# A change to a kernel

A Trainium2 kernel in Tile for eight cores. Each change is traced through the code before it is run; then its result is given, and at the end why.

## The inputs

From the reference program:

~~~python
kernel_name = 'mk_seq_postln_d1_jaxref_r4_4009cc'
~~~

The reference program's inputs, by name, type and shape, before any split over the cores:

~~~text
L0_attn_x: bfloat16 [2, 4096, 256]
L0_attn_sin: bfloat16 [1024, 16]
L0_attn_cos: bfloat16 [1024, 16]
L0_attn_decay: bfloat16 [16, 2, 1]
L0_attn_Wq: bfloat16 [256, 256]
L0_attn_Wv: bfloat16 [256, 256]
L0_attn_Wo: bfloat16 [256, 256]
L0_attn_Wg: bfloat16 [256, 256]
L0_attn_ln_g: bfloat16 [256]
L0_attn_ln_b: bfloat16 [256]
L0_ffn_gate_W: bfloat16 [256, 8]
L0_ffn_W1: bfloat16 [8, 256, 512]
L0_ffn_b1: bfloat16 [8, 512]
L0_ffn_W2: bfloat16 [8, 512, 256]
L0_ffn_b2: bfloat16 [8, 256]
~~~

## The kernel

This version passes the check below.

~~~python
import itertools
import numpy as np
import ml_dtypes
import concourse.bass as bass
import concourse.libnrt as libnrt
import concourse.replica_groups as rgroups
from concourse import mybir
F = mybir.dt.float32
B = mybir.dt.bfloat16
I32 = mybir.dt.int32
U32 = mybir.dt.uint32
ACT = mybir.ActivationFunctionType
ALU = mybir.AluOpType
AX = mybir.AxisListType
C = 56
CP = 64
CH = [2, 2, 2, 2]
EPS = 1e-5
_A = [("id", 128), ("hm", 32), ("bit", 7), ("one", 1), ("e8", 8)]
_B = [("dg", 128), ("off", 128), ("tri", 128), ("io", 64), ("id2", 128)]
def _offsets(spec):
    o, n = {}, 0
    for k, w in spec:
        o[k] = slice(n, n + w)
        n += w
    return o, n
def _tables():
    p = np.arange(128)
    v = {
        "id": np.eye(128),
        "hm": np.stack([(j * 8 + p // 16)[:, None] == np.arange(16)[None] for j in range(2)], 1).reshape(128, 32),
        "bit": np.stack([((127 - p) >> b) & 1 for b in range(7)], 1),
        "one": np.full((128, 1), 1.0 / 256),
        "e8": np.tile(np.arange(8), (128, 1)),
        "dg": np.eye(128) - 1.0 / 256,
        "off": np.full((128, 128), -1.0 / 256),
        "tri": p[:, None] < p[None, :],
        "io": np.tile(np.where(np.arange(64) < C, np.arange(64) + 1, 300), (128, 1)),
        "id2": 2 * np.eye(128),
    }
    return [np.concatenate([np.asarray(v[k], np.float32) for k, _ in s], 1).astype(ml_dtypes.bfloat16) for s in (_A, _B)]
def _carry_masks():
    m = np.zeros((8, 128, 3, 8), np.float32)
    for r in range(8):
        for k in range(3):
            s = r % 4 - 1 - k
            if s >= 0:
                m[r, :, k, (r // 4) * 4 + s] = 1.0
    return m.reshape(8, 128 * 24)
def _phys(arm, r):
    return libnrt.logical_to_physical_core_id(arm.logical - arm.logical % 8 + r, arm.node_id_4)
def _mask(arm, s, r):
    return rgroups.get_dma_mask_from_physical(_phys(arm, s), _phys(arm, r))
def input_shard_spec():
    return {"L0_attn_x": ("core_a", ("core_b", "hbm"), None)}
def kernel(tc, ins, outs):
    nc = tc.nc
    V, S, G, T = nc.vector, nc.scalar, nc.gpsimd, nc.tensor
    x = ins["L0_attn_x"]
    out = outs[0]
    pid = nc.gpsimd.partition_id()
    ta, tb = _tables()
    ca_d = nc.inline_tensor(ta)
    cb_d = nc.inline_tensor(tb)
    msk_d = nc.inline_tensor(_carry_masks())
    (oa, na), (ob_, nb_) = _offsets(_A), _offsets(_B)
    N8 = len(CH)
    with tc.sbuf_pool(name="sb", bufs=1) as sb, tc.sbuf_pool(name="wk", bufs=3) as wk, \
            tc.psum_pool(name="ps", bufs=2) as ps:
        eall = sb.tile([128, 8, 2], F, name="eall")
        every = sb.tile([128, 8, 8 * 256], B, name="every")
        xt = sb.tile([128, 8, 256], B, name="xt")
        csa = sb.tile([128, na], B, name="csa")
        csb = sb.tile([128, nb_], B, name="csb")
        K = {k: csa[:, s] for k, s in oa.items()}
        K.update({k: csb[:, s] for k, s in ob_.items()})
        dec = sb.tile([128, 32], B, name="dec")
        wr = {n: sb.tile([128, 2, 256], B, name="r" + n) for n in ("Wv", "Wq", "Wg", "Wo")}
        rows = sb.tile([36, 128], B, name="rows")
        gw = sb.tile([128, 2, 8], B, name="gw")
        b2r = sb.tile([64, 256], B, name="b2r")
        cmask = sb.tile([128, 3, 8], F, name="cmask")
        W1 = sb.tile([128, 8, 2, 512], B, name="W1")
        W2 = sb.tile([128, 8, 4, 256], B, name="W2")
        def wload(eng, n):
            eng.dma_start(wr[n][:], ins["L0_attn_" + n][:].rearrange("(k p) d -> p k d", p=128))
        nc.sync.dma_start(dec[:], ins["L0_attn_decay"][:].rearrange("h a b -> (h a b)").unsqueeze(0).to_broadcast([128, 32]))
        nc.scalar.dma_start(csa[:], ca_d[:])
        nc.sync.dma_start(xt[:, 0:4], x[0, 0:512, :].rearrange("(b p) d -> p b d", p=128))
        nc.scalar.dma_start(xt[:, 4:8], x[0, 512:1024, :].rearrange("(b p) d -> p b d", p=128))
        wload(nc.sync, "Wv")
        wload(nc.scalar, "Wq")
        wload(nc.sync, "Wg")
        nc.scalar.dma_start(csb[:], cb_d[:])
        wload(nc.sync, "Wo")
        nc.sync.dma_start(rows[0:32], ins["L0_ffn_b1"][:].rearrange("e (c p) -> (e c) p", p=128))
        nc.sync.dma_start(rows[32:34], ins["L0_attn_ln_g"][:].rearrange("(c p) -> c p", p=128))
        nc.sync.dma_start(rows[34:36], ins["L0_attn_ln_b"][:].rearrange("(c p) -> c p", p=128))
        nc.sync.dma_start(gw[:], ins["L0_ffn_gate_W"][:].rearrange("(k p) e -> p k e", p=128))
        ident = K["id"]
        E = mybir.EngineType
        sbt = lambda n, shp, dt=F: sb.tile(shp, dt, name=n)
        mh, warm, wz = sbt("mh", [128, 1]), sbt("warm", [128, 1]), sbt("wz", [128, 512], B)
        sq, fb, R, Q = sbt("sq", [128, 10, 16]), sbt("fb", [128, 7, 16]), sbt("R", [128, 4, 16]), sbt("Q", [128, 8, 16])
        Pb, zb = sbt("Pb", [128, 8, 16], B), sbt("zb", [128, 2, 16], B)
        lamc, lk, tmp16, eloc = sbt("lamc", [128, 2]), sbt("lk", [128, 2]), sbt("tmp16", [128, 2, 16]), sbt("eloc", [128, 2])
        tl, tk = sbt("tl", [128, 2, 16]), sbt("tk", [128, 2, 16])
        coef, cols, gb, nb1 = sbt("coef", [128, 2, 8]), sbt("cols", [128, 36]), sbt("gb", [128, 4]), sbt("nb1", [128, 32])
        WoG, WoB, Ig = (sbt(n, [128, 2, 264], B) for n in ("WoG", "WoB", "Ig"))
        ones, gsn, e8 = sbt("ones", [128, 128], B), sbt("gsn", [128, 8]), sbt("e8", [128, 8])
        xT = sbt("xT", [128, 2, 1024], B)
        wT = {n: sbt("t" + n, [128, 2, 256], B) for n in ("Wv", "Wq", "Wg")}
        most = sbt("most", [128, 1])
        mall = sbt("mall", [128, 8, 1])
        every2 = nc.dram_tensor("every2", [N8, 8, 128, 512], B)
        one1, cnt = sbt("one1", [128, 1], B), sbt("cnt", [1, 64])
        st = sbt("st", [128, 2, 1024])
        carry = sbt("carry", [128, 2])
        hTs = [sbt("hT%d" % i, [128, 4, 2, CP], B) for i in range(8)]
        hm = K["hm"].rearrange("p (j h) -> p j h", j=2)
        bits = K["bit"].unsqueeze(2).to_broadcast([128, 7, 16])
        lam0 = dec[:].rearrange("p (h a) -> p h a", a=2)[:, :, 1]
        def bank(tag, shp, dt=F):
            return ps.tile(shp, dt, name=tag, bufs=3 if tag == "fa" else 1 if tag == "po" else 2)
        def rsq(o, v, shp):
            V.tensor_scalar(o, v, EPS, None, ALU.add)
            G.tensor_tensor(o, o, mh[:].to_broadcast(shp), ALU.pow)
        def cp(eng, dst, src):
            if eng is S:
                S.copy(dst, src)
            else:
                eng.tensor_copy(dst, src)
        def transposes(dst, srcs, eng, tag):
            p = bank(tag, [128, 4, 128], B)
            for i, s_ in enumerate(srcs):
                T.transpose(p[:, i], s_, ident)
            cp(eng, dst, p[:, 0:len(srcs)])
        def wtrans(n, eng, tag):
            transposes(wT[n][:].rearrange("p k (c q) -> p k c q", q=128).rearrange("p k c q -> p (k c) q"),
                       [wr[n][:, c, k * 128:k * 128 + 128] for k in range(2) for c in range(2)], eng, tag)
        def transposes2(b0, eng, tag):
            p = bank(tag, [128, 2, 2, 128], B)
            for k in range(2):
                for b in range(2):
                    T.transpose(p[:, k, b], xt[:, b0 + b, k * 128:k * 128 + 128], ident)
            cp(eng, xT[:, :, b0 * 128:b0 * 128 + 256], p[:].rearrange("p k b q -> p k (b q)"))
        with tc.collective(replica_groups=[list(range(8))], shared_outs=[eall[:], every[:], mall[:], every2[:]], sems=8) as cc:
          with tc.manual_schedule(engines={E.PE, E.DVE, E.Activation, E.Pool, E.SP}):
            V.memset(wz[:], 0.0)
            G.memset(warm[:], 0.0)
            S.activation(warm[:], warm[:], ACT.Tanh)
            pw = bank("ph", [128, 512])
            for _ in range(8):
                T.matmul(pw[:], wz[:, 0:128], wz[:], start=True, stop=True)
            G.memset(b2r[:], 0.0)
            G.dma_start(cmask[:].rearrange("p a b -> p (a b)"), msk_d[bass.ds(pid, 1), :].rearrange("o (p c) -> (o p) c", p=128))
            for b in range(2):
                nc.sync.dma_start(b2r[b * 32:b * 32 + 8], ins["L0_ffn_b2"][:])
            G.memset(mh[:], -0.5)
            G.memset(ones[:], -1.0)
            G.memset(one1[:], 1.0)
            G.memset(most[:], 0.0)
            G.memset(Ig[:], 0.0)
            for h in hTs:
                G.memset(h[:, :, :, C:], 0.0)
            V.tensor_tensor(sq[:, 1], lam0, lam0, ALU.mult)
            V.tensor_copy(sq[:, 0], lam0)
            V.memset(Q[:, 7], 1.0)
            for b in range(1, 4):
                V.tensor_tensor(sq[:, b + 1], sq[:, b], sq[:, b], ALU.mult)
            V.scalar_tensor_tensor(fb[:, 0:4], sq[:, 0:4], 1.0, bits[:, 0:4], ALU.subtract, ALU.mult)
            V.tensor_tensor(sq[:, 5], sq[:, 4], sq[:, 4], ALU.mult)
            V.tensor_scalar(fb[:, 0:4], fb[:, 0:4], 1.0, None, ALU.add)
            V.tensor_tensor(sq[:, 6], sq[:, 5], sq[:, 5], ALU.mult)
            V.tensor_tensor(R[:, 0:2], fb[:, 0:2], fb[:, 2:4], ALU.mult)
            V.tensor_tensor(sq[:, 7], sq[:, 6], sq[:, 6], ALU.mult)
            V.scalar_tensor_tensor(fb[:, 4:7], sq[:, 4:7], 1.0, bits[:, 4:7], ALU.subtract, ALU.mult)
            V.tensor_tensor(sq[:, 8], sq[:, 7], sq[:, 7], ALU.mult)
            V.tensor_copy(Q[:, 6], sq[:, 7])
            V.tensor_scalar(fb[:, 4:7], fb[:, 4:7], 1.0, None, ALU.add)
            V.tensor_tensor(sq[:, 9], sq[:, 8], sq[:, 8], ALU.mult)
            V.tensor_tensor(Q[:, 4:6], Q[:, 6:8], sq[:, 8].unsqueeze(1).to_broadcast([128, 2, 16]), ALU.mult)
            V.tensor_tensor(R[:, 0:2], R[:, 0:2], fb[:, 4:6], ALU.mult)
            V.tensor_tensor(R[:, 2], R[:, 0], fb[:, 6], ALU.mult)
            V.tensor_tensor(Q[:, 0:4], Q[:, 4:8], sq[:, 9].unsqueeze(1).to_broadcast([128, 4, 16]), ALU.mult)
            V.tensor_tensor(R[:, 3], R[:, 1], R[:, 2], ALU.mult)
            V.tensor_tensor(tl[:], hm, sq[:, 0].unsqueeze(1).to_broadcast([128, 2, 16]), ALU.mult)
            V.tensor_tensor(Pb[:], Q[:], R[:, 3].unsqueeze(1).to_broadcast([128, 8, 16]), ALU.mult)
            transposes2(0, S, "py")
            wtrans("Wv", S, "ph")
            zp = bank("fa", [128, 2, 16])
            for k in range(2):
                for j in range(8):
                    T.matmul(zp[:, k], xt[:, j, k * 128:k * 128 + 128], Pb[:, j], start=j == 0, stop=j == 7)
            V.tensor_copy(zb[:], zp[:])
            wtrans("Wq", S, "py")
            ep = bank("fa", [128, 2, 16])
            for j in range(2):
                for k in range(2):
                    T.matmul(ep[:, j], wT["Wv"][:, k, j * 128:j * 128 + 128], zb[:, k], start=k == 0, stop=k == 1)
            V.tensor_tensor(tmp16[:], ep[:], hm, ALU.mult)
            V.tensor_reduce(eloc[:], tmp16[:], AX.X, ALU.add)
            inc = cc.remote_dma_broadcast_einops(eall[:], eloc[:], remote_sem=cc.sems[0], repeat="R p f -> S p R f")
            cc.wait_inc(cc.sems[0], inc, acquire=[eall[:]])
            wtrans("Wg", S, "ph")
            pc = bank("py", [128, 4, 128], B)
            T.transpose(pc[:, 0, 0:36], rows[:], ident[0:36, 0:36])
            po = bank("ph", [128, 4, 128], B)
            for k in range(2):
                for c in range(2):
                    T.transpose(po[:, k * 2 + c], wr["Wo"][:, c, k * 128:k * 128 + 128], ident)
            V.tensor_reduce(lamc[:], tl[:], AX.X, ALU.add)
            V.tensor_tensor(tk[:], hm, sq[:, 9].unsqueeze(1).to_broadcast([128, 2, 16]), ALU.mult)
            V.tensor_copy(cols[:], pc[:, 0, 0:36])
            V.tensor_reduce(lk[:], tk[:], AX.X, ALU.add)
            V.tensor_scalar(gb[:], cols[:, 32:36], 0.5, None, ALU.mult)
            V.tensor_tensor(lk[:], lk[:], lk[:], ALU.mult)
            for j in range(2):
                V.scalar_tensor_tensor(coef[:, j], cmask[:, 2], lk[:, j:j + 1], cmask[:, 1], ALU.mult, ALU.add)
            for j in range(2):
                V.scalar_tensor_tensor(coef[:, j], coef[:, j], lk[:, j:j + 1], cmask[:, 0], ALU.mult, ALU.add)
            pg = bank("py", [128, 2, 8])
            for k in range(2):
                for c in range(2):
                    T.matmul(pg[:, k], wr["Wo"][:, c, k * 128:k * 128 + 128], gw[:, c], start=c == 0, stop=c == 1)
            def fold(w, o):
                for k in range(2):
                    sc = gb[:, o + k:o + k + 1]
                    S.activation(w[:, k, 0:256], po[:, 2 * k:2 * k + 2].rearrange("p a b -> p (a b)"), ACT.Copy, scale=sc)
                    S.activation(w[:, k, 256:264], pg[:, k], ACT.Copy, scale=sc)
            for k in range(2):
                G.tensor_copy(Ig[:, k, k * 128:k * 128 + 128], ident)
                G.tensor_copy(Ig[:, k, 256:264], gw[:, k])
            G.tensor_scalar(nb1[:], cols[:, 0:32], -1.0, None, ALU.mult)
            G.tensor_copy(e8[:], K["e8"])
            for e, h in enumerate(hTs):
                G.tensor_copy(h[:, :, :, C], cols[:, e * 4:e * 4 + 4].unsqueeze(2).to_broadcast([128, 4, 2]))
            D = [dict() for _ in CH]
            first = [sum(CH[:i]) for i in range(N8)]
            def recv_carry():
                ct = sb.tile([128, 2, 8], F, name="ct")
                V.tensor_tensor(ct[:], eall[:].rearrange("p r j -> p j r"), coef[:], ALU.mult)
                V.tensor_reduce(carry[:], ct[:], AX.X, ALU.add)
                V.tensor_copy(W1[:, 0, 0, 0:2], eall[:, 0])
                for e in range(0, 8, 2):
                    for k in range(2):
                        nc.sync.dma_start(W1[:, e:e + 2, k], ins["L0_ffn_W1"][e:e + 2, k * 128:k * 128 + 128, :].rearrange("e p h -> p e h"))
                    nc.sync.dma_start(W2[:, e:e + 2], ins["L0_ffn_W2"][e:e + 2].rearrange("e (c p) d -> p e c d", p=128))
            def pre(ci):
                d = D[ci]
                NB, b0 = CH[ci], first[ci]
                n = NB * 128
                ts = slice(b0 * 128, b0 * 128 + n)
                tg = ("fa", "ph", "py", "fa")[ci]
                if ci:
                    transposes2(b0, S, tg)
                    yield
                pgt = bank(tg, [128, 2, n])
                for j in range(2):
                    for k in range(2):
                        T.matmul(pgt[:, j], wT["Wg"][:, k, j * 128:j * 128 + 128], xT[:, k, ts], start=k == 0, stop=k == 1)
                g2 = sb.tile([128, 2, n], B, name="g2_%d" % ci)
                th = wk.tile([128, 2, n], B, name="th", bufs=2)
                S.activation(th[:], pgt[:], ACT.Tanh, scale=0.5)
                d["g2"] = g2
                d["cx"] = cx = sb.tile([128, NB, 264], F, name="cx_%d" % ci)
                yield
                V.scalar_tensor_tensor(g2[:], th[:], 1.0, pgt[:], ALU.add, ALU.mult)
                yield
                for b in range(NB):
                    pb = bank(tg, [128, 264])
                    for j in range(2):
                        T.matmul(pb[:], xT[:, j, (b0 + b) * 128:(b0 + b) * 128 + 128], Ig[:, j], start=j == 0, stop=False)
                    for j in range(2):
                        T.matmul(pb[:], g2[:, j, b * 128:b * 128 + 128], WoB[:, j], start=False, stop=j == 1)
                    S.copy(cx[:, b], pb[:])
                    yield
            def front(ci):
                d = D[ci]
                NB, b0 = CH[ci], first[ci]
                n = NB * 128
                ts = slice(b0 * 128, b0 * 128 + n)
                g2, cx = d["g2"], d["cx"]
                def proj(w):
                    p = ps.tile([128, 2, n], F, name="fa", bufs=3)
                    for j in range(2):
                        for k in range(2):
                            T.matmul(p[:, j], wT[w][:, k, j * 128:j * 128 + 128], xT[:, k, ts], start=k == 0, stop=k == 1)
                    return p
                y = wk.tile([128, 2, n], B, name="y", bufs=2)
                z1 = wk.tile([128, 2, n], B, name="z1", bufs=2)
                sy = wk.tile([128, 2, n], B, name="sy", bufs=2)
                pv = proj("Wv")
                for j in range(2):
                    ini = carry[:, j:j + 1] if ci == 0 else st[:, j, b0 * 128 - 1:b0 * 128]
                    V.tensor_tensor_scan(st[:, j, ts], lamc[:, j:j + 1].to_broadcast([128, n]), pv[:, j], ini, ALU.mult, ALU.add)
                yield
                pq = proj("Wq")
                V.tensor_tensor(y[:], pq[:], st[:, :, ts], ALU.mult)
                yield
                pcn = ps.tile([128, 2, n], F, name="fa", bufs=3)
                for j in range(2):
                    for k in range(2):
                        T.matmul(pcn[:, j], K["dg"] if k == j else K["off"], y[:, k], start=k == 0, stop=k == 1)
                S.activation(sy[:], pcn[:], ACT.Square)
                V.tensor_tensor(z1[:], pcn[:], g2[:], ALU.mult)
                yield
                pst = ps.tile([128, NB], F, name="fa", bufs=3)
                for b in range(NB):
                    for j in range(2):
                        T.matmul(pst[:, b:b + 1], sy[:, j, b * 128:b * 128 + 128], K["one"], start=j == 0, stop=j == 1)
                ry = wk.tile([128, NB], F, name="ry")
                rsq(ry[:], pst[:], [128, NB])
                pas = []
                for b in range(NB):
                    pa = ps.tile([128, 264], F, name="fa", bufs=3)
                    for j in range(2):
                        T.matmul(pa[:], z1[:, j, b * 128:b * 128 + 128], WoG[:, j], start=j == 0, stop=j == 1)
                    pas.append(pa)
                yield
                r = wk.tile([128, NB, 264], F, name="r", bufs=2)
                mv = wk.tile([128, NB, 2], F, name="mv")
                lg = wk.tile([128, NB, 8], F, name="lg")
                bst = wk.tile([128, NB, V.BN_STATS_DIM], F, name="bst")
                for b in range(NB):
                    V.scalar_tensor_tensor(r[:, b], pas[b][:], ry[:, b:b + 1], cx[:, b], ALU.mult, ALU.add)
                for b in range(NB):
                    V.bn_stats(bst[:, b], r[:, b, 0:256])
                for b in range(NB):
                    V.bn_aggr(mv[:, b], bst[:, b])
                for b in range(NB):
                    V.scalar_tensor_tensor(lg[:, b], gsn[:], mv[:, b, 0:1], r[:, b, 256:264], ALU.mult, ALU.add)
                r1 = wk.tile([128, NB], F, name="r1")
                rsq(r1[:], mv[:, :, 1], [128, NB])
                m8 = wk.tile([128, NB, 8], F, name="m8")
                i8 = wk.tile([128, NB, 8], U32, name="i8")
                for b in range(NB):
                    V.max(m8[:, b], lg[:, b])
                for b in range(NB):
                    V.max_index(i8[:, b], m8[:, b], lg[:, b])
                ix = wk.tile([128, NB, 2], F, name="ix")
                V.tensor_copy(ix[:], i8[:, :, 0:2])
                M = wk.tile([128, NB, 2, 8], F, name="M")
                V.tensor_tensor(M[:], e8[:].unsqueeze(1).unsqueeze(1).to_broadcast([128, NB, 2, 8]),
                                ix[:].unsqueeze(3).to_broadcast([128, NB, 2, 8]), ALU.is_equal)
                mk = wk.tile([128, NB, 8], B, name="mk")
                V.tensor_tensor(mk[:], M[:, :, 0], M[:, :, 1], ALU.add)
                yield
                prk2 = ps.tile([128, 2, NB, 8], F, name="fa", bufs=3)
                prk = prk2[:, 0]
                T.matmul(prk.rearrange("p a b -> p (a b)"), K["tri"], mk[:].rearrange("p a b -> p (a b)"), start=True, stop=True)
                T.matmul(prk2[0:1, 1].rearrange("p a b -> p (a b)"), one1[:], mk[:].rearrange("p a b -> p (a b)"), start=True, stop=True)
                rkb = wk.tile([128, NB, 8], B, name="rkb")
                V.scalar_tensor_tensor(rkb[:], prk, 1.0, mk[:], ALU.add, ALU.mult)
                S.copy(cnt[:, b0 * 8:(b0 + NB) * 8], prk2[0:1, 1].rearrange("p a b -> p (a b)"))
                nm = wk.tile([128, NB], F, name="nm")
                V.scalar_tensor_tensor(nm[:], mv[:, :, 0], -1.0, r1[:], ALU.mult, ALU.mult)
                x1 = wk.tile([128, NB, 256], B, name="x1", bufs=4)
                for b in range(NB):
                    S.activation(x1[:, b], r[:, b, 0:256], ACT.Identity, bias=nm[:, b:b + 1], scale=r1[:, b:b + 1])
                io = K["io"].unsqueeze(1).to_broadcast([128, 8, CP])
                Sds = []
                for b in range(NB):
                    Sd = wk.tile([128, 8, CP], B, name="Sd")
                    V.tensor_tensor(Sd[:], io, rkb[:, b].unsqueeze(2).to_broadcast([128, 8, CP]), ALU.is_equal)
                    Sds.append(Sd)
                Sw = wk.tile([128, NB, 8, CP], B, name="Sw", bufs=4)
                XS = [wk.tile([128, 8, NB, C], B, name="XS%d" % k) for k in range(2)]
                ST = wk.tile([128, NB, 4, 128], B, name="ST", bufs=4)
                d.update(x1=x1, XS=XS, ST=ST)
                yield
                for b in range(NB):
                    Sd = Sds[b]
                    for k in range(2):
                        px = ps.tile([128, 8, C], F, name="fa", bufs=3)
                        T.matmul(px[:], x1[:, b, k * 128:k * 128 + 128], Sd[:, :, 0:C], start=True, stop=True)
                        cp(S if k else V, XS[k][:, :, b], px[:])
                    yield
                bc8 = lambda a: a.unsqueeze(2).to_broadcast([128, NB, 8])
                d8 = wk.tile([128, NB, 8], F, name="d8")
                V.tensor_tensor(d8[:], m8[:], m8[:, :, 0:1].to_broadcast([128, NB, 8]), ALU.subtract)
                V.tensor_tensor(d8[:], d8[:], bc8(r1[:]), ALU.mult)
                ex = wk.tile([128, NB, 8], F, name="ex")
                S.activation(ex[:], d8[:], ACT.Exp)
                Z = wk.tile([128, NB], F, name="Z")
                V.tensor_reduce(Z[:], ex[:], AX.X, ALU.add)
                den = wk.tile([128, NB], F, name="den")
                V.scalar_tensor_tensor(den[:], Z[:], 1e-8, ex[:, :, 0], ALU.mult, ALU.add)
                V.tensor_tensor(den[:], den[:], ex[:, :, 1], ALU.add)
                V.reciprocal(den[:], den[:])
                w12 = wk.tile([128, NB, 2], F, name="w12")
                V.tensor_tensor(w12[:], ex[:, :, 0:2], den[:].unsqueeze(2).to_broadcast([128, NB, 2]), ALU.mult)
                V.tensor_tensor(M[:], M[:], w12[:].unsqueeze(3).to_broadcast([128, NB, 2, 8]), ALU.mult)
                cw = wk.tile([128, NB, 8], F, name="cw")
                V.tensor_tensor(cw[:], M[:, :, 0], M[:, :, 1], ALU.add)
                for b in range(NB):
                    G.tensor_tensor(Sw[:, b], Sds[b][:], cw[:, b].unsqueeze(2).to_broadcast([128, 8, CP]), ALU.mult)
                G.tensor_copy(Sw[:, :, :, C], cw[:])
                cwb = wk.tile([128, NB, 32], B, name="cwb", bufs=4)
                G.memset(cwb[:], 0.0)
                G.tensor_copy(cwb[:, :, 0:8], cw[:])
                co = wk.tile([128, NB, 8], B, name="co", bufs=4)
                G.tensor_scalar(co[:], rkb[:], float(C), None, ALU.is_gt)
                G.tensor_tensor(co[:], co[:], cw[:], ALU.mult)
                d.update(Sw=Sw, cwb=cwb, co=co)
                yield
            def scatter(ci):
                d, NB = D[ci], CH[ci]
                ST, Sw, cwb = d["ST"], d["Sw"], d["cwb"]
                for b in range(NB):
                    transposes(ST[:, b], [Sw[:, b, 2 * q:2 * q + 2].rearrange("p a b -> p (a b)") for q in range(4)], S, "fa")
                    yield
                pct = ps.tile([32 * NB, 128], B, name="fa", bufs=3)
                T.transpose(pct[:], cwb[:].rearrange("p a b -> p (a b)"), ident)
                d["cwT"] = wk.tile([32 * NB, 128], B, name="cwT", bufs=4)
                S.copy(d["cwT"][:], pct[:])
                yield
            def first_layer(ci, e):
                d, NB = D[ci], CH[ci]
                if e == 0:
                    d["ye"] = wk.tile([128, 4, NB, 256], B, name="ye", bufs=4)
                w = NB * C
                ph = ps.tile([128, 4, w], F, name="ph")
                for c in range(4):
                    for k in range(2):
                        T.matmul(ph[:, c], W1[:, e, k, c * 128:c * 128 + 128], d["XS"][k][:, e].rearrange("p a b -> p (a b)"), start=k == 0, stop=k == 1)
                V.tensor_tensor(hTs[e][:, :, 0:NB, 0:C], ph[:].rearrange("p c (b s) -> p c b s", s=C),
                                nb1[:, e * 4:e * 4 + 4].unsqueeze(2).unsqueeze(3).to_broadcast([128, 4, NB, C]), ALU.max)
            def second_layer(ci, q, blocks, eng):
                d = D[ci]
                n = len(blocks)
                py = ps.tile([128, n, 256], F, name="py")
                for b in blocks:
                    for c in range(4):
                        for i in range(2):
                            T.matmul(py[i * 64:i * 64 + 64, b - blocks[0]], hTs[2 * q + i][:, c, b], W2[:, 2 * q + i, c], start=c == 0, stop=c == 3)
                cp(eng, d["ye"][:, q, blocks[0]:blocks[0] + n], py[:])
            def combine(ci, blocks, tag, dst=None):
                d = D[ci]
                n, g0 = len(blocks), first[ci] + blocks[0]
                last = n < CH[ci]
                if dst is not None:
                    ob = dst
                elif ci < 2:
                    ob = wk.tile([128, n, 256], B, name="ob")[:]
                    d["ob"] = ob
                else:
                    ob = every[:, 0, g0 * 256:(g0 + n) * 256].rearrange("p (b d) -> p b d", d=256)
                mv2 = wk.tile([128, n, 2], F, name="mv2")
                po2 = bank(tag, [128, n, 256])
                for k, b in enumerate(blocks):
                    T.matmul(po2[:, k], K["id2"], d["x1"][:, b], start=True, stop=False)
                    T.matmul(po2[:, k], d["cwT"][b * 32:b * 32 + 32], b2r[b * 32:b * 32 + 32], start=False, stop=False)
                    for q in range(4):
                        T.matmul(po2[:, k], d["ST"][:, b, q], d["ye"][:, q, b], start=False, stop=q == 3)
                    bst = wk.tile([128, V.BN_STATS_DIM], F, name="bst2")
                    V.bn_stats(bst[:], po2[:, k])
                    V.bn_aggr(mv2[:, k], bst[:])
                    yield
                r2 = wk.tile([128, n], F, name="r2")
                rsq(r2[:], mv2[:, :, 1], [128, n])
                yield
                if last:
                    V.tensor_scalar(ob[:, 0, :], po2[:, 0], mv2[:, 0, 0:1], r2[:, 0:1], ALU.subtract, ALU.mult)
                else:
                    nm2 = wk.tile([128, n], F, name="nm2")
                    V.scalar_tensor_tensor(nm2[:], mv2[:, :, 0], -1.0, r2[:], ALU.mult, ALU.mult)
                    for k in range(n):
                        S.activation(ob[:, k, :], po2[:, k], ACT.Identity, bias=nm2[:, k:k + 1], scale=r2[:, k:k + 1])
                yield
            def store(g0, n):
                for a_ in range(2):
                    dst = out[a_].rearrange("(r b p) d -> p r b d", r=4, p=128)
                    src = every[:, a_ * 4:a_ * 4 + 4].rearrange("p r (b d) -> p r b d", d=256)
                    for b in range(g0, g0 + n):
                        nc.sync.dma_start(dst[:, :, b], src[:, :, b])
            sems = iter(cc.sems[1:])
            def send(ci, blocks):
                d = D[ci]
                n, g0 = len(blocks), first[ci] + blocks[0]
                cs = slice(g0 * 256, (g0 + n) * 256)
                sem = next(sems)
                if ci < 2:
                    inc = cc.remote_dma_broadcast_einops(every[:, :, cs], d["ob"].rearrange("p a b -> p (a b)"), remote_sem=sem, repeat="R p f -> S p R f")
                    cc.wait_inc(sem, inc, acquire=[every[:, :, cs]])
                    store(g0, n)
                    return
                for arm in tc.SwitchCoreId([E.Pool, E.SP], n=128):
                    rk_ = arm.logical % 8
                    if rk_:
                        a = libnrt.CoreAddress.from_physical(_phys(arm, 0))
                        cc.remote_dma(every[:, rk_, cs], every[:, 0, cs], remote_sem=sem,
                                      pid=a.pnc, routing_id=a.rid, dma_engine_mask=_mask(arm, rk_, 0))
                    else:
                        cc.wait_entry_barrier(synchronizes=[])
                        tot = sum(bin(_mask(arm, s, 0)).count("1") for s in range(1, 8))
                        cc.wait_inc(sem, tot, acquire=[every[:, :, cs]])
                        store(g0, n)
            def tell():
                V.tensor_reduce(most[0:1], cnt[:], AX.X, ALU.max)
                sem = next(sems)
                inc = cc.remote_dma_broadcast_einops(mall[:], most[:], remote_sem=sem, repeat="R p f -> S p R f")
                cc.wait_inc(sem, inc, acquire=[mall[:]])
                full = sbt("full", [1, 1], I32)
                V.tensor_reduce(full[:], mall[0:1].rearrange("p r f -> p (r f)"), AX.X, ALU.max)
                return full
            def spill(cis):
                one = lambda nm, shp, dt=B: wk.tile(shp, dt, name=nm, bufs=1)
                xo, coT, row, ho, aT = (one(nm, [128, n_, 4, 128]) for nm, n_ in (("xo", 2), ("coT", 1), ("row", 1), ("ho", 4), ("aT", 2)))
                pair = [(D[ci], b) for ci in cis for b in range(CH[ci])]
                px = [bank("py", [128, 4, 128], B) for _ in range(2)]
                pc_ = bank("ph", [128, 4, 128], B)
                for n_, (d, b) in enumerate(pair):
                    for k in range(2):
                        T.transpose(px[k][:, n_], d["x1"][:, b, k * 128:k * 128 + 128], ident)
                    T.transpose(pc_[0:8, n_], d["co"][:, b], ident)
                for k in range(2):
                    V.tensor_copy(xo[:, k], px[k][:])
                V.tensor_copy(coT[0:8, 0], pc_[0:8])
                acc = [bank("fa", [128, 4, 128]) for _ in range(2)]
                for e in range(8):
                    pw_ = bank("fa", [128, 4, 128])
                    T.matmul(pw_[:], ident[0:8, e:e + 1].to_broadcast([8, 128]), coT[0:8, 0], start=True, stop=True)
                    V.tensor_copy(row[:, 0], pw_[:])
                    for c in range(4):
                        ph_ = bank("ph", [128, 4, 128])
                        for k in range(2):
                            T.matmul(ph_[:], W1[:, e, k, c * 128:c * 128 + 128], xo[:, k], start=k == 0, stop=k == 1)
                        V.scalar_tensor_tensor(ho[:, c], ph_[:], nb1[:, e * 4 + c:e * 4 + c + 1], row[:, 0], ALU.max, ALU.mult)
                    for c in range(4):
                        for k in range(2):
                            T.matmul(acc[k][:], W2[:, e, c, k * 128:k * 128 + 128], ho[:, c], start=e == 0 and c == 0, stop=e == 7 and c == 3)
                for k in range(2):
                    V.tensor_copy(aT[:, k], acc[k][:])
                for n_, (d, b) in enumerate(pair):
                    pb_ = bank("py", [128, 2, 128], B)
                    for k in range(2):
                        T.transpose(pb_[:, k], aT[:, k, n_], ident)
                    x1b = d["x1"][:, b]
                    V.scalar_tensor_tensor(x1b, pb_[:].rearrange("p a b -> p (a b)"), 0.5, x1b, ALU.mult, ALU.add)
            def step(g, n=1):
                for _ in range(n):
                    if next(g, g) is g:
                        return False
                return True
            def drain(g):
                while step(g):
                    pass
            pres = [pre(i) for i in range(N8)]
            fronts = [front(i) for i in range(N8)]
            step(pres[0])
            fold(WoB, 2)
            fold(WoG, 0)
            pe = bank("py", [128, 8])
            for k in range(2):
                T.matmul(pe[:], ones[:], gw[:, k], start=k == 0, stop=k == 1)
            V.tensor_copy(gsn[:], pe[:])
            recv_carry()
            step(fronts[0])
            step(fronts[0])
            step(pres[0])
            step(pres[1])
            step(pres[1])
            step(fronts[0])
            step(pres[0], 2)
            step(fronts[0])
            step(pres[1], 2)
            step(pres[2], 2)
            step(fronts[0])
            step(pres[1])
            step(fronts[0])
            step(fronts[0], 2)
            step(fronts[0])
          if True:
            drain(fronts[0])
            scat = [scatter(i) for i in range(N8)]
            both = [0, 1]
            todo = []
            lag = None
            fill = itertools.chain(pres[1], fronts[1], pres[2], scat[0], fronts[2], pres[3], scat[1], fronts[3], scat[2], scat[3])
            def work():
                if todo:
                    if isinstance(todo[0], tuple):
                        send(*todo.pop(0))
                    elif not step(todo[0]):
                        todo.pop(0)
                        work()
            for ci in range(N8):
                drain(pres[ci])
                drain(fronts[ci])
                for q in range(4):
                    for i in range(2):
                        first_layer(ci, 2 * q + i)
                        step(fill, 3)
                        if ci == N8 - 1:
                            work()
                    if lag:
                        second_layer(*lag, both if lag[0] < N8 - 1 else [0], S)
                        if lag[1] == 3:
                            drain(scat[lag[0]])
                            todo += [combine(lag[0], both, "po"), (lag[0], both)]
                    lag = (ci, q)
                    step(fill, 3)
                    work()
            for t in todo:
                send(*t) if isinstance(t, tuple) else drain(t)
            z = N8 - 1
            full = tell()
            second_layer(z, 3, [0], S)
            drain(scat[z])
            c0, c1 = combine(z, [0], "fa"), combine(z, [1], "fa")
            for q in range(4):
                second_layer(z, q, [1], V if q % 2 else S)
                step(c0)
            send(z, [0])
            drain(c1)
            send(z, [1])
            full = nc.values_load(full[:], min_val=0, max_val=128)
            with tc.If(full > C, preferred_fallthrough_block=True):
                spill([0, 1])
                spill([2, 3])
                sem, inc = next(sems), 0
                for ci in range(N8):
                    ob = wk.tile([128, 2, 256], B, name="ob")
                    drain(combine(ci, both, "po", ob[:]))
                    inc += cc.remote_dma_broadcast_einops(every2[ci], ob[:].rearrange("p a b -> p (a b)"), remote_sem=sem, repeat="R p f -> S R p f")
                cc.wait_inc(sem, inc, acquire=[every2[:]])
                for ci in range(N8):
                    for r_ in range(8):
                        t0 = (r_ % 4) * 1024 + ci * 256
                        nc.sync.dma_start(out[r_ // 4, t0:t0 + 256, :].rearrange("(b p) d -> p b d", p=128), every2[ci, r_].rearrange("p (b d) -> p b d", d=256))
~~~

## The check

Each version is built for the chip and then run in the instruction-level simulator with its race detector on. The run must end, and the outputs must be finite and agree with the reference within bounds. A version can fail by a data race, a semaphore race, a deadlock, NaN or inf, wrong values, a read of memory that it has not written, or a refusal by the build. The simulator fills memory that was never written with NaN and refuses most reads of bytes that still belong to an earlier tile. Tile gives a tile its slot at its first write; tiles of one tag take their slots in the order in which the code first writes them, while other ready work may be reordered; a deadlock over slots is found when the kernel is built. The race detector takes semaphore waits and drains, with what follows from them, as order. Queue order serves between TensorE's matmuls and transposes, except in the row-tile case below; on another engine it does not order a compute instruction's write after an earlier compute instruction's read, whatever the distance. It also counts as data races, when nothing orders them, two engines on one PSUM bank and 32-partition quadrant, reads included; two matmuls from different row tiles of one tiling mode into one bank and quadrant; and two Pool instructions in which different Q7 cores both read or both write the same 16 partitions, the cores being counted from each operand's start partition. A wait on an engine's compute instruction covers its earlier compute instructions. Most reads of SBUF or PSUM bytes last written under another tensor's name are refused, padding included.

## Change 1, to the kernel above

~~~diff
--- before.py
+++ after.py
@@ -121,7 +121,7 @@
         bits = K["bit"].unsqueeze(2).to_broadcast([128, 7, 16])
         lam0 = dec[:].rearrange("p (h a) -> p h a", a=2)[:, :, 1]
         def bank(tag, shp, dt=F):
-            return ps.tile(shp, dt, name=tag, bufs=3 if tag == "fa" else 1 if tag == "po" else 2)
+            return ps.tile(shp, dt, name=tag, bufs=1 if tag in ("po", "fb") else 2)
         def rsq(o, v, shp):
             V.tensor_scalar(o, v, EPS, None, ALU.add)
             G.tensor_tensor(o, o, mh[:].to_broadcast(shp), ALU.pow)
@@ -268,7 +268,7 @@
                 V.scalar_tensor_tensor(g2[:], th[:], 1.0, pgt[:], ALU.add, ALU.mult)
                 yield
                 for b in range(NB):
-                    pb = bank(tg, [128, 264])
+                    pb = bank("fa" if ci > 1 else tg, [128, 264])
                     for j in range(2):
                         T.matmul(pb[:], xT[:, j, (b0 + b) * 128:(b0 + b) * 128 + 128], Ig[:, j], start=j == 0, stop=False)
                     for j in range(2):
@@ -282,7 +282,7 @@
                 ts = slice(b0 * 128, b0 * 128 + n)
                 g2, cx = d["g2"], d["cx"]
                 def proj(w):
-                    p = ps.tile([128, 2, n], F, name="fa", bufs=3)
+                    p = ps.tile([128, 2, n], F, name="fa", bufs=2)
                     for j in range(2):
                         for k in range(2):
                             T.matmul(p[:, j], wT[w][:, k, j * 128:j * 128 + 128], xT[:, k, ts], start=k == 0, stop=k == 1)
@@ -298,14 +298,14 @@
                 pq = proj("Wq")
                 V.tensor_tensor(y[:], pq[:], st[:, :, ts], ALU.mult)
                 yield
-                pcn = ps.tile([128, 2, n], F, name="fa", bufs=3)
+                pcn = ps.tile([128, 2, n], F, name="fa", bufs=2)
                 for j in range(2):
                     for k in range(2):
                         T.matmul(pcn[:, j], K["dg"] if k == j else K["off"], y[:, k], start=k == 0, stop=k == 1)
                 S.activation(sy[:], pcn[:], ACT.Square)
                 V.tensor_tensor(z1[:], pcn[:], g2[:], ALU.mult)
                 yield
-                pst = ps.tile([128, NB], F, name="fa", bufs=3)
+                pst = ps.tile([128, NB], F, name="fa", bufs=2)
                 for b in range(NB):
                     for j in range(2):
                         T.matmul(pst[:, b:b + 1], sy[:, j, b * 128:b * 128 + 128], K["one"], start=j == 0, stop=j == 1)
@@ -313,12 +313,12 @@
                 rsq(ry[:], pst[:], [128, NB])
                 pas = []
                 for b in range(NB):
-                    pa = ps.tile([128, 264], F, name="fa", bufs=3)
+                    pa = ps.tile([128, 264], F, name="fa", bufs=2)
                     for j in range(2):
                         T.matmul(pa[:], z1[:, j, b * 128:b * 128 + 128], WoG[:, j], start=j == 0, stop=j == 1)
                     pas.append(pa)
                 yield
-                r = wk.tile([128, NB, 264], F, name="r", bufs=2)
+                r = wk.tile([128, NB, 264], F, name="r", bufs=3)
                 mv = wk.tile([128, NB, 2], F, name="mv")
                 lg = wk.tile([128, NB, 8], F, name="lg")
                 bst = wk.tile([128, NB, V.BN_STATS_DIM], F, name="bst")
@@ -332,6 +332,7 @@
                     V.scalar_tensor_tensor(lg[:, b], gsn[:], mv[:, b, 0:1], r[:, b, 256:264], ALU.mult, ALU.add)
                 r1 = wk.tile([128, NB], F, name="r1")
                 rsq(r1[:], mv[:, :, 1], [128, NB])
+                yield
                 m8 = wk.tile([128, NB, 8], F, name="m8")
                 i8 = wk.tile([128, NB, 8], U32, name="i8")
                 for b in range(NB):
@@ -346,7 +347,7 @@
                 mk = wk.tile([128, NB, 8], B, name="mk")
                 V.tensor_tensor(mk[:], M[:, :, 0], M[:, :, 1], ALU.add)
                 yield
-                prk2 = ps.tile([128, 2, NB, 8], F, name="fa", bufs=3)
+                prk2 = bank("fb", [128, 2, NB, 8])
                 prk = prk2[:, 0]
                 T.matmul(prk.rearrange("p a b -> p (a b)"), K["tri"], mk[:].rearrange("p a b -> p (a b)"), start=True, stop=True)
                 T.matmul(prk2[0:1, 1].rearrange("p a b -> p (a b)"), one1[:], mk[:].rearrange("p a b -> p (a b)"), start=True, stop=True)
@@ -372,7 +373,7 @@
                 for b in range(NB):
                     Sd = Sds[b]
                     for k in range(2):
-                        px = ps.tile([128, 8, C], F, name="fa", bufs=3)
+                        px = bank("fb" if ci else ("ph", "py", "fa", "fb")[2 * b + k], [128, 8, C])
                         T.matmul(px[:], x1[:, b, k * 128:k * 128 + 128], Sd[:, :, 0:C], start=True, stop=True)
                         cp(S if k else V, XS[k][:, :, b], px[:])
                     yield
@@ -408,9 +409,9 @@
                 d, NB = D[ci], CH[ci]
                 ST, Sw, cwb = d["ST"], d["Sw"], d["cwb"]
                 for b in range(NB):
-                    transposes(ST[:, b], [Sw[:, b, 2 * q:2 * q + 2].rearrange("p a b -> p (a b)") for q in range(4)], S, "fa")
+                    transposes(ST[:, b], [Sw[:, b, 2 * q:2 * q + 2].rearrange("p a b -> p (a b)") for q in range(4)], S, "fb")
                     yield
-                pct = ps.tile([32 * NB, 128], B, name="fa", bufs=3)
+                pct = bank("fb", [32 * NB, 128], B)
                 T.transpose(pct[:], cwb[:].rearrange("p a b -> p (a b)"), ident)
                 d["cwT"] = wk.tile([32 * NB, 128], B, name="cwT", bufs=4)
                 S.copy(d["cwT"][:], pct[:])
@@ -519,7 +520,7 @@
                 V.tensor_copy(coT[0:8, 0], pc_[0:8])
                 acc = [bank("fa", [128, 4, 128]) for _ in range(2)]
                 for e in range(8):
-                    pw_ = bank("fa", [128, 4, 128])
+                    pw_ = bank("fb", [128, 4, 128])
                     T.matmul(pw_[:], ident[0:8, e:e + 1].to_broadcast([8, 128]), coT[0:8, 0], start=True, stop=True)
                     V.tensor_copy(row[:, 0], pw_[:])
                     for c in range(4):
@@ -567,6 +568,7 @@
             step(pres[1], 2)
             step(pres[2], 2)
             step(fronts[0])
+            step(fronts[0])
             step(pres[1])
             step(fronts[0])
             step(fronts[0], 2)
@@ -577,7 +579,18 @@
             both = [0, 1]
             todo = []
             lag = None
-            fill = itertools.chain(pres[1], fronts[1], pres[2], scat[0], fronts[2], pres[3], scat[1], fronts[3], scat[2], scat[3])
+            def mix(*gs):
+                gs = list(gs)
+                while gs:
+                    for g in list(gs):
+                        if not step(g):
+                            gs.remove(g)
+                        else:
+                            yield
+            def early(i):
+                return itertools.islice(fronts[i], 5)
+            fill = itertools.chain(pres[1], early(1), mix(fronts[1], itertools.chain(pres[2], early(2))), scat[0],
+                                   mix(itertools.chain(fronts[2], scat[1]), itertools.chain(pres[3], early(3))), fronts[3], scat[2], scat[3])
             def work():
                 if todo:
                     if isinstance(todo[0], tuple):
~~~

### Trace

1. The diff in order.
 - `bank`: "fa" drops from 3 slots to 2, "fb" gets 1, "po" keeps 1, and ph and py keep 2 each.
 - `pre`: `pb` takes "fa" for ci 2 and 3. For ci 0 and 1 it keeps `tg` ("fa", "ph").
 - `front`: `proj`, `pcn`, `pst` and `pa` become bufs=2. `r` goes from 2 to 3 bufs. A `yield` follows the `rsq(r1...)` line. `prk2` moves to "fb". `px` moves to "fb", or for ci 0 to ph, py, fa, fb.
 - `scatter`: `transposes` and `pct` move to "fb".
 - `spill`: `pw_` moves to "fb".
 - The scheduled head gains one `step(fronts[0])`. `fill` is rebuilt with `mix` and `early`.

2. PSUM space. The tags are fa 2, fb 1, ph 2, py 2 and po 1, which makes 8 banks of 2 KiB. Before, they were fa 3, ph 2, py 2 and po 1, also 8. The largest fb tile is `transposes`' [128,4,128] bf16 at 1 KiB, `px` [128,8,56] fp32 at 1792 B, or `pw_` at 2048 B. Each fits one bank. The tile name is still the tag through `name=tag`, and every "fa" site now says 2.

3. SBUF space. `r` is [128,2,264] fp32 = 2112 B, one more slot. The large residents per partition are: `every` 32768, W1 16384, W2 16384, `xt` 4096, `xT` 4096, `st` 8192, hTs 8×1024, four wr 4096 in all, wT 3072, cx 4×2112, g2 4×1024, and WoG, WoB and Ig about 3200. That is roughly 110 KiB. In wk: Sw 4×2048, ST 4×2048, ye 4×4096, x1 4×1024, Sd 3×1024, XS 2×3×1792, th, y, z1 and sy 8 KiB, r 6336, and spill tiles 10 KiB. That is near 74 KiB. The sum is about 184 KiB plus small tiles, against 208 KiB. Growth is 2 KiB on a build that fits, and the margin is not within 5 KiB.

4. Can a front hold more than two "fa" tiles? The two `pa` tiles are live across a yield: they are written in part 4 (`pst`, then `pas`) and read only in part 5 by `scalar_tensor_tensor(r[:, b], pas[b][:]...)`. With two slots, anything that writes an "fa" tile between those parts waits for a read that the code writes later. Tags are first written in code order, so a tile written between them would have to wait for a release emitted afterwards. Is there such a writer? This needs the order in each place.

5. The scheduled head, by front 0's yields: F1 (pv scan), F2 (pq), F3 (pcn), F4 (pst, pa pair), F5 (r through r1, new), F6 (M, mk), F7 (prk, x1, Sds), F8 and F9 (px), F10 (weights).
 The calls after `recv_carry` run F1, F2, pres[0] g2, pres[1] transposes2 ("ph"), pres[1] pgt ("ph"), F3, pres[0] twice (pb "fa"), F4, pres[1] twice (g2, then pb in "ph"), pres[2] twice (transposes2 in "py", pgt in "py"), F5, F6 (added), pres[1] (pb "ph"), F7, F8 and F9, F10.
 Between F4 and F5 only ph and py are written, so `pas` keep both fa slots safely. Before F4, pb's two fa tiles are each copied by `S.copy` at once.

6. Inside F4 itself: pst takes one fa slot, pa0 the other, and pa1 needs pst's slot. pst is read by `rsq(ry[:], pst[:], ...)`, written before pa. That V instruction precedes pa1 in code and depends only on pst's matmuls and `mh`, so the slot is released. pcn was read by S and V in F3, so it is free too.

7. Head slots for ph and py with unread tiles. pgt of pres[1] sits in ph from its matmul until its `g2` step. Between them come F3, pb fa tiles and F4, then g2 reads it, then pb ph. Only one ph is held. pgt of pres[2] sits in py from the head; its reader g2 runs in `fill` later. F8's px tags for ci 0 are b=0: k0 "ph", k1 "py"; b=1: "fa", "fb". The py px takes the other py slot, which held pres[2]'s transposes2 tile, released by its copy, which is in code before. py then alternates: the next py writer would want pgt's slot if slots were a strict rotation. A free pool gives any free slot, and px is copied at once. Either way, the next py writer matters.

8. After the head: `second_layer` writes "py" as [128,n,256], from q=1 of ci 0. Pgt2 in py is held until fill reaches pres[2]'s `g2` step. The passing code also held it through its fill order pres[1], fronts[1], pres[2]. Now early(1) comes first, then `mix` alternates fronts[1] with pres[2]. With one free py slot, second_layer tiles go through one at a time, each read by `cp` immediately. Under strict rotation the second following tile would wait for `g2`, which comes later in fill. How many fill steps pass first? fill: pres[1] is exhausted or has no yield left (its steps: transposes, pgt, g2, pb, pb = 5, all taken). early(1) is 5 steps, F1..F5, then mix. Each first_layer takes 3 steps, two per q plus 3 makes 9 per q. Before the first second_layer (q=1, after two first_layers) there are 9 + 6 = 15 steps. Steps 6 on alternate F6, pres[2] g2, so g2 falls at step 7. It is read before any second_layer in ci 0. Closed.

9. Now "fa" in `fill`. early(1): F4 leaves pas1, F5 reads them before ending step 5, since islice takes five yields F1..F5. The new yield after r1 is exactly the fifth, and `islice` stops without asking for a sixth. So early never ends with pas outstanding. First mix: fronts[1] from F6 uses only fb (prk2, px); its partner pres[2] g2, pb in fa, then early(2) F1..F5 in fa. One side only uses fa. Between early(2)'s F4 and F5 the partner runs an fb step, or nothing. No fa writer intervenes.

10. Does fb have a holder across a yield? prk2 is read by V and `S.copy(cnt...)` inside F7; px by cp at once; transposes by S; pct by S. All fb tiles release within the step that writes them. scat[0] follows the first mix. In the second mix, fronts[2] from F6 and scat[1] (fb) meet pres[3] and early(3). Pres[3] has tg "fa": transposes2 is copied at once, pgt "fa" is held over one yield until g2 with one other fa slot. The partner uses fb only. pb then uses "fa" after g2. Closed.

11. Outside fill, other fa writers at the time are `combine(z, ..., "fa")`, after fill has been drained by `drain(fronts[ci])`. Do main-loop drains break the chain between F4 and F5? `drain(pres[ci]); drain(fronts[ci])` run the remaining steps of that generator. For ci=1: pres[1] is done. At ci=0 there are 4×9 = 36 steps: 5 early, then the mix: fronts[1] has F6..F10 = 5, pres[2] 3 (g2, pb, pb), early(2) 5, making 13; scat[0] 3; second mix: fronts[2] 5, scat[1] 3, pres[3] 5, early(3) 5, making 18. Total 39 against 36 steps, so fill nearly finishes the second mix in ci=0. It ends there past F4 of front 3? Side A has 8 steps and side B 10; sixteen alternate, then B's last two, F4 and F5. Mix begins at step 22 (1-based), and step 36 is its 15th: A8. Then ci=1 continues: drain(pres[1]) and drain(fronts[1]) touch nothing. The remainder B8 (F3), F4, F5 run in one `step(fill, 3)`. No outsider writes fa.

12. Data order in the moved work. Scat[1] in the second mix follows fronts[2] in its own chain; fronts[1] finished in the first mix, so `d["Sw"]` exists. Front 2's `ini` reads `st[:, j, b0*128-1]` written by front 1's F1, earlier in code; front 3's F1 follows front 2's. `early(2)` reads `d["g2"]` and `d["cx"]` from pres[2], which precedes it in its chain. fronts[i] is created lazily, so no read happens early.

13. wk slots with fronts interleaved. front 1 F6..F10 runs against front 2 F1..F5. Tiles crossing: `mv`, `r1`, `lg` with bufs 3, `r` 3. F5 of front 2 writes lg, mv, bst and r1 while front 1's are live: two of three. r: front 1's r is last read in F7. Front 1 is at F10 by F2 of front 2 anyway. XS of ci 2 is written in the second mix within ci=0, and XS of ci 3 comes with front 3's F8, outside the mix. XS has 3 slots: ci 0, 1, 2 fit. fronts[3] F6 on runs in ci=1, with XS of ci 0 read by `first_layer(0, ...)`, finished. F6 and F7 are steps 40 and 41, F8 step 42, after first_layer(1,0). XS0 is free. `Sd` 3 slots: Sds of ci 1 are read by px and, in F10, by G; front 2's F7 comes later, after front 1's F10. Fine. Sw, x1, ST, cwT, co and cwb have 4.

14. `first_layer` "ph" and head px "ph": after the head all ph readers are emitted. pb of pres[1] is copied. `send` and `work` order in ci=0 is unchanged. `cnt` slices are disjoint; all fronts finish before `tell`.

15. Spill: acc takes both fa slots for the whole loop; pw_ now uses fb, so no third fa is needed. Before acc, fa tiles of combine are read. `pb_` py, `px` py 2 and pc_ ph fit as before.

16. Engine and race check: manual_schedule ends before `if True`, so the head's written order is the issue order there. F6 inserted before pres[1]'s pb puts V work earlier; Pool's r1 pow is waited on only by F7. Every PSUM reader pairs with slot releases tracked by Tile. New bank users share no live bank. px's S and V copies for ci≥1 take the one fb bank serially.

17. The riskiest access is pa1 and the pair `pas` holding both fa slots across a yield; in `fill` the islice of five ends after the r reads, and no fa writer intervenes. A pass is forecast, with slot deadlock as the residual doubt.

Verdict before the run: it passes the check (chance of passing: 83 in 100).

### Result

The version passed the check.

## Why change 1 passed

A near version deadlocked:

~~~text
concourse.bass_interp.DeadlockException: Deadlock detected!
Tile fa_2384 (needed by I-2385, InstMatmult from kernel.py::524) is waiting for a slot of tag 'fa' (without tag= or offset=, a tile's tag is its name) of pool 'ps' (bufs=2); all of that tag's slots are held by fa_2355, fa_2356.
Tile ph_2395 (needed by I-2396, InstMatmult from kernel.py::529) is waiting for a slot of tag 'ph' (without tag= or offset=, a tile's tag is its name) of pool 'ps' (bufs=2); all of that tag's slots are held by ph_2387, ph_2391.
If the tiles on a line above must be live at the same time, raise bufs= for their tag or give some of them another tag.
[cut]
~~~

From that version to this one:

~~~diff
--- before.py
+++ after.py
@@ -521,5 +521,5 @@
                 acc = [bank("fa", [128, 4, 128]) for _ in range(2)]
                 for e in range(8):
-                    pw_ = bank("fa", [128, 4, 128])
+                    pw_ = bank("fb", [128, 4, 128])
                     T.matmul(pw_[:], ident[0:8, e:e + 1].to_broadcast([8, 128]), coT[0:8, 0], start=True, stop=True)
                     V.tensor_copy(row[:, 0], pw_[:])
~~~

The tightest place is `spill`. `acc = [bank("fa", [128, 4, 128]) for _ in range(2)]` holds two slots from the first `acc` matmul (e=0) until `V.tensor_copy(aT[:, k], acc[k][:])` after the loop, and change 1 leaves "fa" only two slots. `pw_ = bank("fb", [128, 4, 128])` keeps the per-expert row off them. Its one fb bank is read at once by `V.tensor_copy(row[:, 0], pw_[:])`, so each expert reuses it. In the kernel before the change "fa" had three slots, and the third served `pw_`.

The near version left `pw_` on "fa". Its message says `fa_2384` waits while `fa_2355, fa_2356` hold both slots; by the count that follows, these are the two `acc` tiles. Counting tiles and instructions from there (`pw_`, matmul, copy; four groups of `ph_`, two matmuls and one vector op; eight acc matmuls) gives 2384 for `pw_` at e=1. `acc` is freed only after e=7, so that wait never ends. `ph_2387` and `ph_2391` stay held because their reader multiplies by `row[:, 0]`, which needs that `pw_`; `ph_2395` then waits.

The rule, that a tile waits while its tag's slots are all held, comes from the message. It is found at build time, so nothing reaches a chip.

The trace in hindsight. The forecast was right, and step 15 decided it: "acc takes both fa slots for the whole loop; pw_ now uses fb, so no third fa is needed." Step 17 nevertheless named the `pas` pair as riskiest; in `fill` that pair is read before the islice of five ends, and no fa writer intervenes.
Step 11 is false in "fill has been drained by drain(fronts[ci])": fill holds 50 steps (39 + 5 + 3 + 3), 36 run in ci=0, and `step(fill, 3)` takes the last 14 in ci=1.
Step 16 is false in "waited on only by F7": F10 also reads r1, in `bc8(r1[:])`. It is also false in "F6 inserted before pres[1]'s pb puts V work earlier": before the change one step already ran r through mk at that place, and the new yield with the added `step(fronts[0])` only splits it in two, so the head's order is unchanged.
Step 13 is false in "while front 1's are live": in the first mix front 1's F10 is written before front 2's F2, so the last reads of front 1's lg, mv, bst and r1 all come before front 2's F5 in the code.
Step 6 is false in adding `mh` to what the V instruction depends on: `mh` is read by the Pool `pow` that follows it in `rsq`.
Step 7's strict rotation of slots was a guess; step 8 closes it by reading pgt at fill step 7. The pass settles the slot doubt left in step 17.

To carry over. When a PSUM tag loses a slot, count for every site of that tag, rarely run branches such as `spill` included, the tiles held across a loop plus the one each trip needs, and check that the moved tile is read before its next trip.
